# A change to a kernel

A Trainium2 kernel in Tile. Each change is traced through the code before it is run; then its result is given, and at the end why.

## The inputs

From the reference program:

~~~python
kernel_name = 'mk_cond_resid_d4_seqx_r4_c012d0'
~~~

The reference program's inputs, by name, type and shape:

~~~text
x: float32 [64, 64, 512]
itok_B_0_15: int32 [64]
itok_B_0_6: int32 [64]
itok_Bx257_0_4111: int32 [64, 257]
itok_B_37_3939: int32 [64]
itok_B_0_7: int32 [64]
fside_8xS_0: float32 [8, 64]
L0_cond_W: float32 [16, 512, 512]
L0_cond_b: float32 [16, 512]
L1_cond_W: float32 [512, 512]
L1_cond_A: float32 [8, 16, 512]
L1_cond_Bm: float32 [8, 512, 16]
L1_cond_scalings: float32 [8]
L2_cond_Wq: float32 [512, 512]
L2_cond_Wk: float32 [256, 512]
L2_cond_Wv: float32 [256, 512]
L2_cond_Wo: float32 [512, 512]
L2_cond_q_norm_scale: float32 [64]
L2_cond_k_norm_scale: float32 [64]
L2_cond_k_blocks: float32 [4112, 4, 16, 64]
L2_cond_v_blocks: float32 [4112, 4, 16, 64]
L3_cond_weights: float32 [8, 64, 64]
~~~

## The kernel

This version passes the check below. Parts that the changes do not touch are left out, as marked.

~~~python
from contextlib import ExitStack
import numpy as np
import concourse.bacc as bacc
import concourse.bass as bass
import concourse.tile as tile
from concourse import mybir
from concourse._compat import with_exitstack
from concourse.bass_utils import run_bass_kernel_spmd
from concourse.masks import make_identity
F32 = mybir.dt.float32
I32 = mybir.dt.int32
AF = mybir.ActivationFunctionType
ALU = mybir.AluOpType
AX = mybir.AxisListType
PSUM = bass.MemoryType.PSUM
DRAM = bass.MemoryType.DRAM
B, T, D = 64, 64, 512
NTOK = B * T
KC = D // 128
E = 16
NA, RANK = 8, 16
H, G, HD = 8, 4, 64
BLOCK, NBLK, WINDOW = 16, 257, 256
HALF = HD // 2
EPS = 1e-6
THETA = 10000.0
SCALE = 256.0 ** -0.5
NSUB = 8
NR = (WINDOW - 1 + T + BLOCK - 1 + BLOCK - 1) // BLOCK
NW = (T + BLOCK - 1 + BLOCK - 1) // BLOCK
NPOS = WINDOW + T
NM = 2 * WINDOW + T
NEG = -1.0e30
JOLD = (WINDOW - 1 + BLOCK - 1) // BLOCK + 1
OLD = B * JOLD * BLOCK
GROUPS = [1, 1, 2] + [4] * 7
NG = len(GROUPS)
T0 = [sum(GROUPS[:g]) for g in range(NG)]
LATE = 8
NT = NTOK // 128
PI = float(np.pi)
def bc(ap, shape):
    return ap.to_broadcast(list(shape))
@with_exitstack
def body(ctx: ExitStack, tc: tile.TileContext, a: dict, out: bass.AP):
    nc = tc.nc
    V, S, P, TE = nc.vector, nc.scalar, nc.gpsimd, nc.tensor
    dram = ctx.enter_context(tc.tile_pool(name="dram", bufs=1, space=DRAM))
    kvd = dram.tile([OLD + NTOK, 2 * G * HD], F32, name="kvd")
    x2d = dram.tile([NTOK, D], F32, name="x2d")
    maskd = dram.tile([128, NM], F32, name="maskd")
    qTd = dram.tile([NT * 128, 2 * 2 * 2 * T], F32, name="qTd")
# ... lines 53 to 55 left out
    const = ctx.enter_context(tc.tile_pool(name="const", bufs=1))
    ident = const.tile([128, 128], F32, name="ident")
    idxn = const.tile([128, 2, B], I32, name="idxn")
    idxh = const.tile([128, NT], I32, name="idxh")
    tok1 = const.tile([1, 4, B], I32, name="tok1")
    cut = const.tile([1, B], I32, name="cut")
    cidx = const.tile([128, JOLD, BLOCK // 4], I32, name="cidx")
    eye2 = const.tile([128, 64], F32, name="eye2")
    late = ctx.enter_context(tc.tile_pool(name="late", bufs=1))
    wq = late.tile([128, KC, D], F32, name="wq")
    gain = late.tile([128, 2, 2, HALF], F32, name="gain")
    gsw = late.tile([128, 2, 2, HALF], F32, name="gsw")
    epst = late.tile([128, 1], F32, name="epst")
    ring = ctx.enter_context(tc.tile_pool(name="ring", bufs=7, space=PSUM))
    pyp = ctx.enter_context(tc.tile_pool(name="pyp", bufs=1, space=PSUM))
    def bank(name):
        return ring.tile([128, 512], F32, tag="ring", name=name)
    x2s, qrs, trig = {}, {}, {}
    def gains(kind, i, pool, X):
        cg = pool.tile([128, HD], F32, name=f"cg{kind}", bufs=2 if kind else LATE)
        sg = pool.tile([128, HD], F32, name=f"sg{kind}", bufs=2 if kind else LATE)
        for t, gn, tr in ((cg, gain, "cos"), (sg, gsw, "sin")):
            X.tensor_tensor(
                t.rearrange("p (h f) -> p h f", h=2), gn[:, kind],
                bc(trig[tr, i // 8][:, i % 8 : i % 8 + 1, :], [128, 2, HALF]), ALU.mult,
            )
        return cg, sg
    def turned(ps, n, to, pool, X, kind, cg, sg):
        psv = ps[:, : n * HD].rearrange("p (h d) -> p h d", d=HD)
        sq = pool.tile([128, n, HD], F32, name=f"sq{kind}", bufs=2)
        S.activation(sq, psv, AF.Square)
        ss = pool.tile([128, n], F32, name=f"ss{kind}", bufs=2)
        V.tensor_reduce(ss, sq, AX.X, ALU.add)
        S.activation(ss, ss, AF.Sqrt, bias=epst, scale=1.0 / HD)
        yield
        rs = pool.tile([128, n], F32, name=f"rs{kind}")
        V.reciprocal(rs, ss)
        qn = pool.tile([128, n, HD], F32, name=f"qn{kind}", bufs=2)
        V.tensor_tensor(qn, psv, bc(rs[:, :, None], [128, n, HD]), ALU.mult)
        yield
        t2 = sq
        for f in range(2):
            fs, of = slice(f * HALF, (f + 1) * HALF), slice((1 - f) * HALF, (2 - f) * HALF)
            V.tensor_tensor(t2[:, :, fs], qn[:, :, of], bc(sg[:, None, fs], [128, n, HALF]), ALU.mult)
        V.tensor_tensor(qn, qn, bc(cg[:, None, :], [128, n, HD]), ALU.mult)
        X.tensor_tensor(to, qn, t2, ALU.add)
    def product(i, w, name, pool=None):
        ps = pool.tile([128, 512], F32, name="py") if pool else bank(name)
        for c in range(KC):
            TE.matmul(ps, x2s[i][:, c, :], w[:, c, :], start=c == 0, stop=c == KC - 1)
        return ps
    def parts_q(i, pq, X, cs=None):
        qr = late.tile([128, H, HD], F32, name="qr", bufs=2)
        qrs[i] = qr.rearrange("p h d -> p (h d)")
        return turned(pq, H, qr, late, X, 0, *(cs or gains(0, i, late, X)))
    def copies(to, pool, ahead):
        waiting = []
        to = to.rearrange("(p j q r) d -> p j q (r d)", p=128, q=BLOCK // 4, r=2)
        for j in range(JOLD):
            for q in range(BLOCK // 4):
                st = pool.tile([128, 2 * 2 * G * HD], F32, name="st", tag="st")
                P.indirect_dma_start(
                    out=st, out_offset=None, in_=a["kvc"].rearrange("(n r) d -> n (r d)", r=2),
                    in_offset=bass.IndirectOffsetOnAxis(ap=cidx[:, j, q : q + 1], axis=0),
                )
                waiting.append((to[:, j, q], st))
                if len(waiting) > ahead:
                    nc.sync.dma_start(*waiting.pop(0))
                yield
        for w in waiting:
            nc.sync.dma_start(*w)
    def run(parts):
        for _ in parts:
            pass
    def turn_q(i, pool=late):
        qrf = qrs.pop(i)
        pqt = bank("pqt")
        for c in range(KC):
            TE.transpose(pqt[:, c * 128 : (c + 1) * 128], qrf[:, c * 128 : (c + 1) * 128], ident)
        qT = pool.tile([128, 2, 2, 2, T], F32, name="qTs", bufs=2 if pool is late else 4)
        for gp in range(2):
            S.copy(
                qT[:, gp].rearrange("p b h t -> p h b t"),
                pqt[:, gp * 256 : (gp + 1) * 256].rearrange("p (h b t) -> p h b t", h=2, b=2),
            )
        nc.sync.dma_start(
            qTd[i * 128 : (i + 1) * 128, :], qT.rearrange("p g b h t -> p (g b h t)")
        )
    with ExitStack() as pa:
        wp = pa.enter_context(tc.tile_pool(name="wp", bufs=4))
        xp = pa.enter_context(tc.tile_pool(name="xp", bufs=5))
        wk = pa.enter_context(tc.tile_pool(name="wk", bufs=1))
        x1p = pa.enter_context(tc.tile_pool(name="x1p", bufs=8))
        wts = pa.enter_context(tc.tile_pool(name="wts", bufs=1))
        ab = pa.enter_context(tc.tile_pool(name="ab", bufs=2))
        su = pa.enter_context(tc.tile_pool(name="su", bufs=1))
        tt = pa.enter_context(tc.tile_pool(name="tt", bufs=1))
        op = pa.enter_context(tc.tile_pool(name="op", bufs=5))
        nc.sync.dma_start(tok1.rearrange("p k b -> p (k b)"), a["toks"])
        idcol = su.tile([B, 1], I32, name="idcol")
        nc.scalar.dma_start(idcol, a["toks"][:, 0:B].rearrange("o b -> b o"))
        toki = su.tile([128, 4, B], I32, name="toki")
        nc.scalar.dma_start(toki.rearrange("p k b -> p (k b)"), a["toks"].partition_broadcast(128))
        invf = su.tile([128, HALF], F32, name="invf")
        nc.scalar.dma_start(invf, a["invf"].partition_broadcast(128))
        nc.scalar.dma_start(
            gain.rearrange("p k h f -> p (k h f)"), a["gains"].partition_broadcast(128)
        )
        make_identity(nc, ident)
        pidx = su.tile([128, 1], I32, name="pidx")
        P.iota(pidx, pattern=[[0, 1]], base=0, channel_multiplier=1)
        brow = su.tile([B, D], F32, name="brow", tag="valp")
        P.indirect_dma_start(
            out=brow, out_offset=None, in_=a["b0"],
            in_offset=bass.IndirectOffsetOnAxis(ap=idcol[:, 0:1], axis=0),
        )
        xs, w0s, x1s, s0s = {}, {}, {}, {}
        def load_x(i):
            xs[i] = xp.tile([128, KC, 128], F32, name="xt")
            nc.sync.dma_start(xs[i].rearrange("p c t -> p (c t)"), a["xT"][i * 128 : (i + 1) * 128, :])
        def load_w0(i, parts=1, queues=(nc.sync, nc.sync)):
            w0s[i] = []
            for b, queue in zip((2 * i, 2 * i + 1), queues):
                w = wp.tile([128, KC, D], F32, name="w")
                r = queue.value_load(tok1[0:1, 0, b : b + 1], min_val=0, max_val=E - 1)
                for n in range(parts):
                    cs = slice(n * KC // parts, (n + 1) * KC // parts)
                    queue.dma_start(
                        w[:, cs], a["W0"][bass.ds(r, 1)].rearrange("a (c p) o -> p (a c) o", p=128)[:, cs]
                    )
                w0s[i].append(w)
        def load_next(i):
            if i + 2 < NT:
                load_x(i + 2)
                load_w0(i + 2)
        def layer0(i, bias=True):
            p0 = bank("p0")
            for c in range(KC):
                for h in range(2):
                    hs = slice(h * T, (h + 1) * T)
                    TE.matmul(p0[hs, :], xs[i][:, c, hs], w0s[i][h][:, c, :], start=c == 0, stop=c == KC - 1)
            w0s.pop(i)
            s0 = s0s[i] = wk.tile([128, D], F32, name="s0")
            S.copy(s0, p0)
            if bias:
                add_bias(i)
        def add_bias(i):
            x1 = x1s[i] = x1p.tile([128, KC, 128], F32, name="x1")
            for c in range(KC):
                P.tensor_tensor(
                    x1[:, c, :].rearrange("p (b t) -> p b t", t=T),
                    xs[i][:, c, :].rearrange("p (b t) -> p b t", t=T),
                    bc(biasT[:, c, 2 * i : 2 * i + 2, None], [128, 2, T]), ALU.add,
                )
            xs.pop(i)
        def turn0(i):
            x1 = x1s[i]
            s0 = s0s.pop(i)
            pt = bank("pt")
            for c in range(KC):
                TE.transpose(pt[:, c * 128 : (c + 1) * 128], s0[:, c * 128 : (c + 1) * 128], ident)
            V.tensor_tensor(x1, pt.rearrange("p (c t) -> p c t", c=KC), x1, ALU.add)
        w1 = wts.tile([128, KC, D], F32, name="w1")
        wkv = wts.tile([128, KC, D], F32, name="wkv")
        def load_weight(t, name):
            nc.sync.dma_start(t, a[name].rearrange("(c p) f -> p c f", p=128))
        aos, bos = {}, {}
        def load_a(o, qs=range(8)):
            if o not in aos:
                aos[o] = ab.tile([128, 4, 2 * RANK, KC], F32, name="ao")
            ao = aos[o]
            for q in qs:
                b = 8 * o + q
                r = nc.sync.value_load(tok1[0:1, 1, b : b + 1], min_val=0, max_val=NA - 1)
                nc.sync.dma_start(
                    ao[:, q // 2, q % 2 * RANK : (q % 2 + 1) * RANK].rearrange("p r c -> p (r c)"),
                    a["aT"][bass.ds(r, 1)].rearrange("a p f -> p (a f)"),
                )
        def load_b(o):
            bo = ab.tile([128, D + 1], F32, name="bo")
            P.indirect_dma_start(
                out=bo, out_offset=None, in_=a["bmT"],
                in_offset=bass.IndirectOffsetOnAxis(ap=idxb[:, o : o + 1], axis=0),
            )
            bos[o] = bo
        def scale_b(o):
            V.tensor_scalar(bos[o][:, :D], bos[o][:, :D], bos[o][:, D:], None, ALU.mult)
        load_x(0)
        load_w0(0, KC, (nc.sync, nc.scalar))
        load_weight(w1, "w1T")
        load_a(0, range(2))
        load_x(1)
        load_w0(1)
        load_a(0, range(2, 4))
        load_weight(wkv, "wkvT")
        kvi = su.tile([128, 1], I32, name="kvi")
        tabi = su.tile([128, NBLK], I32, name="tabi")
        for h in range(2):
            hs = slice(h * B, (h + 1) * B)
            nc.scalar.dma_start(kvi[hs], a["toks"][:, 3 * B :].rearrange("o b -> b o"))
            nc.scalar.dma_start(tabi[hs], a["tab"])
        pidxf = su.tile([128, 1], F32, name="pidxf")
        V.tensor_copy(pidxf, pidx)
        p64 = su.tile([128, 1], I32, name="p64")
        V.tensor_scalar(p64, pidx, 63, None, ALU.bitwise_and)
        p64f = su.tile([128, 1], F32, name="p64f")
        V.tensor_copy(p64f, p64)
        pos = su.tile([128, NT], F32, name="pos")
        for h in range(2):
            hs = slice(h * 64, (h + 1) * 64)
            V.tensor_scalar(pos[hs], toki[hs, 3, h::2], p64f[hs], None, ALU.add)
        p16 = su.tile([128, 1], I32, name="p16")
        V.tensor_scalar(p16, pidx, 4, None, ALU.logical_shift_right)
        p16f = su.tile([128, 1], F32, name="p16f")
        V.tensor_copy(p16f, p16)
        r16 = su.tile([128, 1], I32, name="r16")
        V.tensor_scalar(r16, pidx, 15, None, ALU.bitwise_and)
        r16f = su.tile([128, 1], F32, name="r16f")
        V.tensor_copy(r16f, r16)
        mine = su.tile([128, 8], F32, name="mine")
        P.iota(mine, pattern=[[1, 8]], base=0, channel_multiplier=0, allow_small_or_imprecise_dtypes=True)
        V.tensor_scalar(mine, mine, p16f, None, ALU.is_equal)
        adf = su.tile([128, 8, 8], F32, name="adf")
        V.tensor_copy(adf.rearrange("p o q -> p (o q)"), toki[:, 1, :])
        V.tensor_tensor(adf, adf, bc(mine[:, None, :], [128, 8, 8]), ALU.mult)
        ado = su.tile([128, 8], F32, name="ado")
        V.tensor_reduce(ado, adf, AX.X, ALU.add)
        idxb = su.tile([128, 8], I32, name="idxb")
        V.tensor_scalar(idxb, ado, float(RANK), r16f, ALU.mult, ALU.add)
        load_b(0)
        own2 = su.tile([128, 2], F32, name="own2")
        odd = su.tile([128, 1], I32, name="odd")
# ... lines 288 to 290 left out
        def rotation(o):
            sh = [128, 8, HALF]
            lo, hi = 8 * o, 8 * o + 8
            def tmp(name, dt=F32):
                t = tt.tile([128, NBLK], dt, name=name, tag=name)
                return t[:, : 8 * HALF].rearrange("p (n f) -> p n f", f=HALF)
            ang = tmp("ang")
            V.tensor_tensor(
                ang, bc(pos[:, lo:hi, None], sh), bc(invf[:, None, :], sh), ALU.mult
            )
            C1 = 6.28125
            C2 = 2.0 * np.pi - C1
            for name, turn, shift in (("sin", 0.0, 0.0), ("cos", 0.25, 0.5 * PI)):
                r = trig[name, o] = late.tile(sh, F32, name=name, bufs=2)
                ni = tmp("ni", I32)
                V.tensor_scalar(ni, ang, 1.0 / (2.0 * np.pi), turn, ALU.mult, ALU.add)
                nf = tmp("nf")
                V.tensor_copy(nf, ni)
                V.scalar_tensor_tensor(r, nf, -C1, ang, ALU.mult, ALU.add)
                V.scalar_tensor_tensor(r, nf, -float(C2), r, ALU.mult, ALU.add)
                if shift:
                    V.tensor_scalar(r, r, shift, None, ALU.add)
                yield
                for cmp, edge, by in ((ALU.is_gt, PI, -2.0 * PI), (ALU.is_lt, -PI, 2.0 * PI)):
                    V.tensor_scalar(nf, r, edge, by, cmp, ALU.mult)
                    V.tensor_tensor(r, r, nf, ALU.add)
                V.tensor_scalar(r, r, 3.1415925, -3.1415925, ALU.min, ALU.max)
                yield
                S.activation(r, r, AF.Sin)
        def scalars():
            V.tensor_scalar(gain, gain, 1.0, None, ALU.add)
            V.tensor_scalar(gain[:, 0], gain[:, 0], SCALE, None, ALU.mult)
            V.tensor_scalar(gsw[:, :, 0, :], gain[:, :, 1, :], -1.0, None, ALU.mult)
            V.tensor_copy(gsw[:, :, 1, :], gain[:, :, 0, :])
            V.memset(epst, EPS)
            V.tensor_tensor(eye2, ident[:, :64], ident[:, 64:], ALU.add)
            scale_b(0)
        io = su.tile([128, NBLK], F32, name="io")
        P.iota(io, pattern=[[1, NBLK]], base=0, channel_multiplier=0,
               allow_small_or_imprecise_dtypes=True)
        io16 = su.tile([128, BLOCK], F32, name="io16")
        P.iota(io16, pattern=[[1, BLOCK]], base=0, channel_multiplier=0,
               allow_small_or_imprecise_dtypes=True)
        oldr = su.tile([128, 3, B], F32, name="old")
        P.iota(oldr, pattern=[[0, 3], [JOLD * BLOCK // 2, B]], base=0, channel_multiplier=0,
               allow_small_or_imprecise_dtypes=True)
        half4 = su.tile([128, BLOCK // 4], F32, name="half4")
        for h in range(2):
            P.iota(half4[h * B : (h + 1) * B], pattern=[[1, BLOCK // 4]], base=h * BLOCK // 4, channel_multiplier=0,
                   allow_small_or_imprecise_dtypes=True)
        hb = B // 2
        tb = su.tile([128, hb], F32, name="tb")
        P.iota(tb, pattern=[[T, hb]], base=1, channel_multiplier=0, allow_small_or_imprecise_dtypes=True)
        def windows():
            ipos = su.tile([128, 3], F32, name="ipos")
            V.tensor_copy(ipos[:, 0:1], pidxf)
            V.tensor_scalar(ipos[:, 1:2], pidx, 128.0, None, ALU.add)
            V.tensor_scalar(ipos[:, 2:3], p64f, 256.0, None, ALU.add)
            V.tensor_scalar(cut, tok1[:, 3, :], -1.0, WINDOW - 1.0, ALU.mult, ALU.add)
            V.tensor_scalar(cut, cut, 0.0, None, ALU.max)
            s0 = su.tile([128, 1], I32, name="s0")
            V.tensor_scalar(s0, kvi, -(WINDOW - 1.0), 0.0, ALU.add, ALU.max)
            s1 = su.tile([128, 1], I32, name="s1")
            V.tensor_scalar(s1, s0, 4, None, ALU.arith_shift_right)
            sf = su.tile([128, 1], F32, name="sf")
            V.tensor_copy(sf, s1)
            so = su.tile([128, 1], I32, name="so")
            V.tensor_scalar(so, s0, BLOCK - 1, None, ALU.bitwise_and)
            bits = su.tile([128, 4], I32, name="bits")
            bitf = su.tile([128, 4], F32, name="bitf")
# ... lines 361 to 365 left out
            w0 = su.tile([128, 1], I32, name="w0")
            V.tensor_scalar(w0, kvi, 4, None, ALU.arith_shift_right)
            wf = su.tile([128, 1], F32, name="wf")
            V.tensor_copy(wf, w0)
            oi = su.tile([128, 1], I32, name="oi")
            V.tensor_scalar(oi, kvi, BLOCK - 1, None, ALU.bitwise_and)
            stat = su.tile([128, NW + 2], F32, name="stat")
            V.tensor_copy(stat[:, NW : NW + 1], oi)
            V.tensor_copy(stat[:, NW + 1 :], so)
            tabf = tt.tile([128, NBLK], F32, name="tabf", tag="tabf")
            V.tensor_copy(tabf, tabi)
            rel = tt.tile([128, NBLK], F32, name="rel", tag="rel")
            wt = su.tile([128, NR], F32, name="wt")
            pick = tt.tile([128, NBLK], F32, name="pick", tag="pick")
# ... lines 380 to 388 left out
            V.scalar_tensor_tensor(
                cidx, bc(wt[:, :JOLD, None], [128, JOLD, BLOCK // 4]), BLOCK / 2.0,
                bc(half4[:, None, :], [128, JOLD, BLOCK // 4]), ALU.mult, ALU.add,
            )
            yield
            ns = NW + 2
            diag = su.tile([B, B, ns], F32, name="diag", tag="big")
            V.tensor_tensor(
                diag, bc(ident[:B, :B, None], [B, B, ns]), bc(stat[:B, None, :], [B, B, ns]), ALU.mult
            )
            ones = su.tile([B, 128], F32, name="ones")
# ... lines 400 to 405 left out
            wo_b = su.tile([128, B], F32, name="wo_b")
            V.tensor_copy(wo_b, psv[:, :, NW + 1])
            nf = NW - 2
            wep = su.tile([128, hb, 2], F32, name="wep")
            wem = su.tile([128, hb, nf], F32, name="wem")
            off = su.tile([128, hb], F32, name="off")
# ... lines 412 to 418 left out
            basm = su.tile([128, hb, nf], F32, name="basm")
# ... lines 420 to 423 left out
            valp = su.tile([128, BLOCK, hb, 2], F32, name="valp", tag="valp")
            both = su.tile([128, 2, BLOCK, hb], F32, name="both", tag="big")
# ... lines 426 to 434 left out
            own = su.tile([128, NR, BLOCK], F32, name="own")
# ... lines 436 to 439 left out
            hit = su.tile([128, BLOCK, 2 * hb], F32, name="hit", tag="big")
            for j in range(NR):
                V.scalar_tensor_tensor(
                    hit, bc(wepf[:, None, :], [128, BLOCK, 2 * hb]), wt[:, j : j + 1], valf,
                    ALU.is_equal, ALU.mult,
                )
                V.tensor_reduce(own[:, j, :], hit, AX.X, ALU.max)
                yield
            mid = su.tile([128, NR], F32, name="mid")
            jn = NR // 3
            for j0 in range(0, NR, jn):
                sm = [128, jn, nf * hb]
                hm = hit.rearrange("p o e -> p (o e)")[:, : jn * nf * hb].rearrange("p (j e) -> p j e", j=jn)
                V.tensor_tensor(hm, bc(wt[:, j0 : j0 + jn, None], sm), bc(wemf[:, None, :], sm), ALU.is_equal)
                V.tensor_tensor(hm, hm, bc(basf[:, None, :], sm), ALU.mult)
                V.tensor_reduce(mid[:, j0 : j0 + jn], hm, AX.X, ALU.max)
                yield
            so = [128, NR, BLOCK]
            full = hit.rearrange("p o e -> p (o e)")[:, : NR * BLOCK].rearrange("p (j o) -> p j o", o=BLOCK)
            V.tensor_tensor(full, bc(mid[:, :, None], so), bc(io16[:, None, :], so), ALU.add)
            V.scalar_tensor_tensor(full, bc(mid[:, :, None], so), 0.0, full, ALU.is_gt, ALU.mult)
            V.tensor_tensor(own, own, full, ALU.max)
            own = own.rearrange("p j o -> p (j o)")
# ... lines 463 to 473 left out
            half2 = su.tile([128, 128], F32, name="half2")
            for h in range(2):
                V.tensor_copy(half2[:, h * 64 : (h + 1) * 64], own[:, 256:NPOS])
            row = su.tile([128, 3, B], I32, name="row")
            for c in range(3):
                V.tensor_scalar(
                    row[:, c, :], wo_b, ipos[:, c : c + 1], JOLD * BLOCK - 1.0, ALU.add, ALU.min
                )
            yield
            part = su.tile([128, 3, B], I32, name="part")
            pfl = su.tile([128, 3, B], F32, name="pfl")
# ... lines 485 to 488 left out
            ):
                V.tensor_scalar(part, row, *ops)
                V.tensor_copy(pfl, part)
                V.scalar_tensor_tensor(oldr, pfl, by, oldr, ALU.mult, ALU.add)
            yield
            for c in range(3):
                yield
                po = bank("pow")
                TE.transpose(po[:, :128], own[:, c * 128 : (c + 1) * 128] if c < 2 else half2, ident)
                oh = su.tile([128, B], F32, name="oh")
                om = su.tile([128, B], F32, name="om")
# ... lines 500 to 505 left out
                if c < 2:
                    V.tensor_tensor(idxn[:, c, :], om, oh, ALU.add)
                else:
                    for h in range(2):
                        hs = slice(h * 64, (h + 1) * 64)
                        V.tensor_tensor(idxh[hs], om[hs, h::2], oh[hs, h::2], ALU.add)
        x2ns = {}
        bg, old, turns, asked, made = windows(), copies(kvd[:OLD], op, 3), {}, [], []
        def layer1(tiles):
            o = tiles[0] // 4
            ps = slice(32 * (tiles[0] % 4), 32 * (tiles[-1] % 4) + 32)
            pxa = bank("pxa")
            for c in range(KC):
                for i in tiles:
                    j = i % 4
                    TE.matmul(
                        pxa[32 * j : 32 * j + 32, :128], aos[o][:, j, :, c], x1s[i][:, c, :],
                        start=c == 0, stop=c == KC - 1,
                    )
            xa = wk.tile([128, 2, T], F32, name="xa", bufs=2)
            V.tensor_tensor(
                xa[ps], pxa[ps, :128].rearrange("p (b t) -> p b t", t=T), bc(own2[ps, :, None], [ps.stop - ps.start, 2, T]),
                ALU.mult,
            )
            if tiles[0] % 4 == 0 and o:
                scale_b(o)
            p1 = {}
            for i in tiles:
                p1[i] = bank("p1")
                for c in range(KC):
                    TE.matmul(p1[i], x1s[i][:, c, :], w1[:, c, :], start=c == 0, stop=False)
                x1s.pop(i)
                if i > 3:
                    next(bg, None)
                    next(old, None)
            for i in tiles:
                js = slice(32 * (i % 4), 32 * (i % 4) + 32)
                TE.matmul(
                    p1[i], xa[js].rearrange("p b t -> p (b t)"), bos[o][js, :D], start=False, stop=True
                )
            for i in tiles:
                x2n = x2ns[i] = wk.tile([128, D], F32, name="x2n", bufs=4)
                S.copy(x2n, p1[i])
                nc.sync.dma_start(x2d[i * 128 : (i + 1) * 128, :], x2n)
        def turn_x2(i):
            x2n, pt = x2ns.pop(i), bank("px2")
            for c in range(KC):
                TE.transpose(pt[:, c * 128 : (c + 1) * 128], x2n[:, c * 128 : (c + 1) * 128], ident)
            x2 = x2s[i] = late.tile([128, KC, 128], F32, name="x2", bufs=LATE)
            S.copy(x2.rearrange("p c t -> p (c t)"), pt)
        def keep_kv(i, pk, X):
            kvn = wk.tile([128, 2 * G * HD], F32, name="kvn", bufs=2)
            to = kvn[:, : G * HD].rearrange("p (h d) -> p h d", d=HD)
            run(turned(pk, G, to, wk, X, 1, *gains(1, i, wk, P)))
            S.copy(kvn[:, G * HD :], pk[:, G * HD :])
            nc.sync.dma_start(kvd[OLD + i * 128 : OLD + (i + 1) * 128], kvn)
        scalars()
        biasT = su.tile([128, KC, B], F32, name="biasT")
        layer0(0, False)
        pb = bank("pb")
        for c in range(KC):
            TE.transpose(pb[:, c * B : (c + 1) * B], brow[:, c * 128 : (c + 1) * 128], ident[:B, :B])
        S.copy(biasT.rearrange("p c b -> p (c b)"), pb[:, : KC * B])
        add_bias(0)
        turn0(0)
        load_next(0)
        load_weight(wq, "wqT")
        load_a(0, range(4, 8))
        for c in range(KC):
            cs = slice(c * 128, (c + 1) * 128)
            V.tensor_tensor(w1[:, c, cs], w1[:, c, cs], ident, ALU.add)
        def far():
            um = su.tile([128, NM], F32, name="um")
            for h in range(2):
                P.iota(um[h * 64 : (h + 1) * 64], pattern=[[1, NM]], base=0, channel_multiplier=-1,
                       allow_small_or_imprecise_dtypes=True)
            V.tensor_scalar(um, um, -0.5 * (WINDOW - 1), None, ALU.add)
            V.tensor_tensor(um, um, um, ALU.mult)
            V.tensor_scalar(um, um, 0.25 * WINDOW * WINDOW, NEG, ALU.is_gt, ALU.mult)
            nc.sync.dma_start(maskd, um)
        tiles = [list(range(t, t + n)) for t, n in zip(T0, GROUPS)]
        def other(i):
            next(bg, None)
            next(bg, None)
            o = (i + 2) // 8
            if 0 < o < NT // 8 and i <= 8 * o + 2:
                next(turns.setdefault(o, rotation(o)), None)
            if i > 3:
                for _ in range(2 - i % 2):
                    next(old, None)
        for g in range(NG - 1):
            layer1(tiles[g])
            if g == 0:
                run(rotation(0))
            elif g == 1:
                far()
            n, m = len(tiles[g]), len(tiles[g + 1])
            for k in range(m):
                i0, i = tiles[g + 1][k], tiles[g][k * n // m] if (k + 1) % (m // n) == 0 else None
                layer0(i0)
                load_next(i0)
                other(i0)
                if i0 % 4 == 1 and i0 // 4 + 1 < NT // 4:
                    load_a(i0 // 4 + 1)
                    load_b(i0 // 4 + 1)
                if i is not None:
                    turn_x2(i)
                q = asked.pop() if asked and i is not None else None
                if q is not None:
                    pq = product(q, wq, "pq")
                turn0(i0)
                if q is not None:
                    run(parts_q(q, pq, P))
                    made.append(q)
                if i is not None:
                    keep_kv(i, product(i, wkv, "pk"), P)
                    if i < NT - LATE:
                        asked.append(i)
                    if len(made) > 1:
                        turn_q(made.pop(0))
        layer1(tiles[-1])
        i = NT - LATE
        run(parts_q(i, product(i, wq, "pq"), P))
        made.append(i)
        cs = {i: gains(0, i, late, P) for i in range(NT - LATE + 1, NT)}
        while len(made) > 1:
            turn_q(made.pop(0))
        for i in tiles[-1]:
            turn_x2(i)
        for i in tiles[-1]:
            keep_kv(i, product(i, wkv, "pk"), V if i == NT - 1 else P)
            next(old, None)
            next(bg, None)
        turn_q(made.pop(0))
        for rest in (bg, old, *turns.values()):
            assert next(rest, "done") == "done"
    kvp = ctx.enter_context(tc.tile_pool(name="kvp", bufs=4))
    bp = ctx.enter_context(tc.tile_pool(name="bp", bufs=2))
    kvs, kTs, mbs, prs, pTs, oTs, qTs, pairs, x3s = {}, {}, {}, {}, {}, {}, {}, {}, {}
    def load_kv(i):
        kv = kvs[i] = kvp.tile([128, 5, 2 * G * HD], F32, name="kv")
        for n in range(5):
            at = idxn[:, n % 2, 2 * i + n // 2 :][:, :1] if n < 4 else idxh[:, i : i + 1]
            P.indirect_dma_start(
                out=kv[:, n, :], out_offset=None, in_=kvd,
                in_offset=bass.IndirectOffsetOnAxis(ap=at, axis=0),
            )
    def after_keys(i):
        seen = bp.tile([1, 1], F32, name="seen")
        P.tensor_copy(seen, kTs[i][0:1, 0, 0:1])
    def load_q(i, queue=nc.sync):
        qT = qTs[i] = bp.tile([128, 2, 2, 2, T], F32, name="qT", bufs=4)
        queue.dma_start(
            qT.rearrange("p g b h t -> p (g b h t)"), qTd[i * 128 : (i + 1) * 128, :]
        )
    def load_mask(i):
        mb = mbs[i] = bp.tile([128, 2, NPOS], F32, name="mb", bufs=3)
        for h in range(2):
            r = nc.sync.value_load(cut[0:1, 2 * i + h : 2 * i + h + 1], min_val=0, max_val=WINDOW - 1)
            if h == 0:
                nc.sync.dma_start(mb[:, 0, :], maskd[:, bass.ds(r, NPOS)])
            else:
                nc.sync.dma_start(mb[:, 1, T:], maskd[:, bass.ds(r, WINDOW)])
                nc.sync.dma_start(mb[:, 1, :T], maskd[:, WINDOW:][:, bass.ds(r, T)])
    def load_pair(i):
        x2n = bp.tile([128, D], F32, name="x2r", bufs=3)
        nc.sync.dma_start(x2n, x2d[i * 128 : (i + 1) * 128, :])
        w3 = bp.tile([128, T + 1], F32, name="w3", bufs=5)
        for h in range(2):
            hs, os_ = slice(h * T, (h + 1) * T), slice((1 - h) * T, (2 - h) * T)
            r = nc.sync.value_load(tok1[0:1, 2, 2 * i + h : 2 * i + h + 1], min_val=0, max_val=NSUB - 1)
            w = a["w3b"][bass.ds(r, 1)].rearrange("a c f -> (a c) f")
            if i % 2 == 0 or i == NT - 1:
                nc.sync.dma_start(w3[hs], w)
            else:
                nc.sync.dma_start(w3[hs, :T], w[:, :T])
                nc.sync.dma_start(w3[os_, T:], w[:, T:])
        pairs[i] = (x2n, w3)
    def add_one(i):
        w3 = pairs[i][1]
        P.tensor_tensor(w3[:, :T], w3[:, :T], eye2, ALU.add)
    def keys(i):
        kv = kvs[i]
        kT = kTs[i] = bp.tile([128, 2, 2 * NPOS], F32, name="kT")
        for gp in range(2):
            pk = bank("pkt")
            for n, c in enumerate((0, 1, 4)):
                TE.transpose(pk[:, n * 128 : (n + 1) * 128], kv[:, c, gp * 128 : (gp + 1) * 128], ident)
            S.copy(kT[:, gp, :384], pk[:, :384])
        pk = bank("pkt")
        for gp in range(2):
            for c in range(2):
                n = 2 * gp + c
                TE.transpose(pk[:, n * 128 : (n + 1) * 128], kv[:, 2 + c, gp * 128 : (gp + 1) * 128], ident)
        S.copy(kT[:, :, 384:], pk.rearrange("p (g n) -> p g n", g=2))
    def scores(i):
        kT, mb, qT = kTs.pop(i), mbs.pop(i), qTs.pop(i)
        pr = bp.tile([128, G, 2 * NPOS], F32, name="pr")
        mx = bp.tile([128, G, 2], F32, name="mx")
        sm = bp.tile([128, G, 2], F32, name="sm")
# ... lines 706 to 725 left out
    def normalise(i, gp):
        pr, sm = prs[i]
        gs = slice(2 * gp, 2 * gp + 2)
        V.reciprocal(sm[:, gs], sm[:, gs])
        for g in (2 * gp, 2 * gp + 1):
            for b2 in range(2):
                p = pr[:, g, b2 * NPOS : (b2 + 1) * NPOS]
                V.tensor_scalar(p, p, sm[:, g, b2 : b2 + 1], None, ALU.mult)
    def turn(i):
        pr, _ = prs.pop(i)
        pT = pTs[i] = bp.tile([128, G + 1, 512], F32, name="pT")
        for g in range(G):
            pt = bank("ppt")
            for n, at in enumerate((0, 128, 384, 512)):
                TE.transpose(pt[:, n * 128 : (n + 1) * 128], pr[:, g, at : at + 128], ident)
            (S.copy if g % 2 else V.tensor_copy)(pT[:, g, :], pt)
        pt = bank("ppt")
        for g in range(G):
            TE.transpose(pt[:, g * 128 : (g + 1) * 128], pr[:, g, 256:384], ident)
        S.copy(pT[:, G, :], pt)
    def attend(i):
        kv, pT = kvs.pop(i), pTs.pop(i)
        oT = oTs[i] = bp.tile([128, KC, 2, T], F32, name="oT")
        po = [bank("po") for _ in range(2)]
        def product(b2, g, rows, n, c, m, start, stop):
            gp, g2 = divmod(g, 2)
            TE.matmul(
                po[b2][g2 * 64 : (g2 + 1) * 64, gp * 128 : (gp + 1) * 128],
                kv[rows, n, (G + g) * HD : (G + g + 1) * HD], pT[rows, c, m * 128 : (m + 1) * 128],
                start=start, stop=stop,
            )
# ... lines 757 to 768 left out
    def project(i, ring=False, parts=1):
        py, oT = bank("py") if ring else pyp.tile([128, 512], F32, name="py"), oTs.pop(i)
        x3 = x3s[i] = bp.tile([128, D], F32, name="x3", bufs=4)
# ... lines 772 to 781 left out
    def last(i):
# ... lines 783 to 789 left out
        for k in range(2):
            x3s.pop(i + k)
            w3 = pairs.pop(i + k)[1]
            res = bp.tile([128, D], F32, name="res", bufs=3)
# ... lines 794 to 800 left out
    def last_one(i, parts):
        x3, w3 = x3s.pop(i), pairs.pop(i)[1]
        for p in range(parts):
            fs = slice(p * D // parts, (p + 1) * D // parts)
            pz = bank("pz")
            for h in range(2):
                hs = slice(h * T, (h + 1) * T)
                TE.matmul(pz[hs, fs], w3[hs, :T], x3[hs, fs], start=True, stop=True)
            res = bp.tile([128, D], F32, name="res", bufs=3)
            S.activation(res[:, fs], pz[:, fs], AF.Identity, bias=w3[:, T:])
            nc.sync.dma_start(out[i * 128 : (i + 1) * 128, fs], res[:, fs])
# ... lines 812 to 815 left out
    parts = {}
    for i in range(NT - LATE + 1, NT - 1):
        pq = product(i, wq, "pq")
        parts[i] = parts_q(i, pq, V, cs[i])
# ... lines 820 to 828 left out
    wo = bp.tile([128, KC, D], F32, name="wo", bufs=1)
# ... lines 830 to 858 left out
        elif s in (2, 3):
# ... lines 860 to 881 left out
):
    n = np.asarray
    def heads(w):
        return n(w).reshape(2, 2, 2, HD, D).transpose(0, 2, 1, 3, 4).reshape(D, D)
    def rows(kv):
        return n(kv).transpose(0, 2, 1, 3).reshape(-1, G * HD)
# ... lines 888 to 912 left out
    for name, v in arrays.items():
        v = np.ascontiguousarray(v)
        in_map[f"in_{name}"] = v
        aps[name] = nc.dram_tensor(f"in_{name}", v.shape, mybir.dt.from_np(v.dtype), kind="ExternalInput").ap()
    out = nc.dram_tensor("out_0", (NTOK, D), F32, kind="ExternalOutput").ap()
# ... lines 918 to 922 left out
~~~

## The check

Each version is built for the chip and then run in the instruction-level simulator with its race detector on. The run must end, and the outputs must be finite and agree with the reference within bounds. A version can fail by a data race, a semaphore race, a deadlock, NaN or inf, wrong values, a read of memory that it has not written, or a refusal by the build. The simulator fills memory that was never written with NaN and refuses most reads of bytes that still belong to an earlier tile. Tile gives a tile its slot at its first write; tiles of one tag take their slots in the order in which the code first writes them, while other ready work may be reordered; a deadlock over slots is found when the kernel is built.

## Change 1, to the kernel above

~~~diff
--- before.py
+++ after.py
@@ -152,18 +152,25 @@
         tt = pa.enter_context(tc.tile_pool(name="tt", bufs=1))
         op = pa.enter_context(tc.tile_pool(name="op", bufs=5))
         nc.sync.dma_start(tok1.rearrange("p k b -> p (k b)"), a["toks"])
-        idcol = su.tile([B, 1], I32, name="idcol")
-        nc.scalar.dma_start(idcol, a["toks"][:, 0:B].rearrange("o b -> b o"))
-        toki = su.tile([128, 4, B], I32, name="toki")
-        nc.scalar.dma_start(toki.rearrange("p k b -> p (k b)"), a["toks"].partition_broadcast(128))
-        invf = su.tile([128, HALF], F32, name="invf")
-        nc.scalar.dma_start(invf, a["invf"].partition_broadcast(128))
-        nc.scalar.dma_start(
-            gain.rearrange("p k h f -> p (k h f)"), a["gains"].partition_broadcast(128)
-        )
         make_identity(nc, ident)
         pidx = su.tile([128, 1], I32, name="pidx")
         P.iota(pidx, pattern=[[0, 1]], base=0, channel_multiplier=1)
+        one = su.tile([1, 128], F32, name="one")
+        V.memset(one, 1.0)
+        tokf = su.tile([1, 4, B], F32, name="tokf")
+        V.tensor_copy(tokf, tok1)
+        ptok = bank("ptok")
+        TE.matmul(ptok[:B, 4 * B : 4 * B + 1], tokf[:, 0, :], one[:, :1], start=True, stop=True)
+        for h in range(2):
+            TE.matmul(
+                ptok[h * B : (h + 1) * B, 4 * B + 1 : 4 * B + 2], tokf[:, 3, :], one[:, :1], start=True, stop=True
+            )
+        TE.matmul(ptok[:, : 4 * B], one, tokf.rearrange("p k b -> p (k b)"), start=True, stop=True)
+        toki = ptok[:, : 4 * B].rearrange("p (k b) -> p k b", k=4)
+        idcol = su.tile([B, 1], I32, name="idcol")
+        V.tensor_copy(idcol, ptok[:B, 4 * B : 4 * B + 1])
+        kvi = su.tile([128, 1], I32, name="kvi")
+        V.tensor_copy(kvi, ptok[:, 4 * B + 1 : 4 * B + 2])
         brow = su.tile([B, D], F32, name="brow", tag="valp")
         P.indirect_dma_start(
             out=brow, out_offset=None, in_=a["b0"],
@@ -174,16 +181,19 @@
             xs[i] = xp.tile([128, KC, 128], F32, name="xt")
             nc.sync.dma_start(xs[i].rearrange("p c t -> p (c t)"), a["xT"][i * 128 : (i + 1) * 128, :])
         def load_w0(i, parts=1, queues=(nc.sync, nc.sync)):
-            w0s[i] = []
-            for b, queue in zip((2 * i, 2 * i + 1), queues):
-                w = wp.tile([128, KC, D], F32, name="w")
-                r = queue.value_load(tok1[0:1, 0, b : b + 1], min_val=0, max_val=E - 1)
-                for n in range(parts):
-                    cs = slice(n * KC // parts, (n + 1) * KC // parts)
-                    queue.dma_start(
-                        w[:, cs], a["W0"][bass.ds(r, 1)].rearrange("a (c p) o -> p (a c) o", p=128)[:, cs]
+            w0s[i] = [wp.tile([128, KC, D], F32, name="w") for _ in range(2)]
+            def row(h):
+                b = 2 * i + h
+                return queues[h].value_load(tok1[0:1, 0, b : b + 1], min_val=0, max_val=E - 1)
+            first = [row(h) for h in range(2)] if parts > 1 else []
+            for n in range(parts):
+                cs = slice(n * KC // parts, (n + 1) * KC // parts)
+                for h in range(2):
+                    r = first[h] if first else row(h)
+                    queues[h].dma_start(
+                        w0s[i][h][:, cs],
+                        a["W0"][bass.ds(r, 1)].rearrange("a (c p) o -> p (a c) o", p=128)[:, cs],
                     )
-                w0s[i].append(w)
         def load_next(i):
             if i + 2 < NT:
                 load_x(i + 2)
@@ -191,11 +201,13 @@
         def layer0(i, bias=True):
             p0 = bank("p0")
             for c in range(KC):
+                if c == KC - 1 and not bias:
+                    turn_bias()
                 for h in range(2):
                     hs = slice(h * T, (h + 1) * T)
                     TE.matmul(p0[hs, :], xs[i][:, c, hs], w0s[i][h][:, c, :], start=c == 0, stop=c == KC - 1)
             w0s.pop(i)
-            s0 = s0s[i] = wk.tile([128, D], F32, name="s0")
+            s0 = s0s[i] = wk.tile([128, D], F32, name="s0", bufs=2)
             S.copy(s0, p0)
             if bias:
                 add_bias(i)
@@ -208,13 +220,17 @@
                     bc(biasT[:, c, 2 * i : 2 * i + 2, None], [128, 2, T]), ALU.add,
                 )
             xs.pop(i)
-        def turn0(i):
+        def turn0(i, parts=1):
             x1 = x1s[i]
             s0 = s0s.pop(i)
             pt = bank("pt")
-            for c in range(KC):
-                TE.transpose(pt[:, c * 128 : (c + 1) * 128], s0[:, c * 128 : (c + 1) * 128], ident)
-            V.tensor_tensor(x1, pt.rearrange("p (c t) -> p c t", c=KC), x1, ALU.add)
+            for n in range(parts):
+                lo, hi = n * KC // parts, (n + 1) * KC // parts
+                for c in range(lo, hi):
+                    TE.transpose(pt[:, c * 128 : (c + 1) * 128], s0[:, c * 128 : (c + 1) * 128], ident)
+                V.tensor_tensor(
+                    x1[:, lo:hi], pt[:, lo * 128 : hi * 128].rearrange("p (c t) -> p c t", t=128), x1[:, lo:hi], ALU.add
+                )
         w1 = wts.tile([128, KC, D], F32, name="w1")
         wkv = wts.tile([128, KC, D], F32, name="wkv")
         def load_weight(t, name):
@@ -248,12 +264,12 @@
         load_w0(1)
         load_a(0, range(2, 4))
         load_weight(wkv, "wkvT")
-        kvi = su.tile([128, 1], I32, name="kvi")
+        invf = su.tile([128, HALF], F32, name="invf")
+        nc.sync.dma_start(invf, a["invf"].partition_broadcast(128))
+        nc.sync.dma_start(gain.rearrange("p k h f -> p (k h f)"), a["gains"].partition_broadcast(128))
         tabi = su.tile([128, NBLK], I32, name="tabi")
         for h in range(2):
-            hs = slice(h * B, (h + 1) * B)
-            nc.scalar.dma_start(kvi[hs], a["toks"][:, 3 * B :].rearrange("o b -> b o"))
-            nc.scalar.dma_start(tabi[hs], a["tab"])
+            nc.sync.dma_start(tabi[h * B : (h + 1) * B], a["tab"])
         pidxf = su.tile([128, 1], F32, name="pidxf")
         V.tensor_copy(pidxf, pidx)
         p64 = su.tile([128, 1], I32, name="p64")
@@ -276,8 +292,9 @@
         P.iota(mine, pattern=[[1, 8]], base=0, channel_multiplier=0, allow_small_or_imprecise_dtypes=True)
         V.tensor_scalar(mine, mine, p16f, None, ALU.is_equal)
         adf = su.tile([128, 8, 8], F32, name="adf")
-        V.tensor_copy(adf.rearrange("p o q -> p (o q)"), toki[:, 1, :])
-        V.tensor_tensor(adf, adf, bc(mine[:, None, :], [128, 8, 8]), ALU.mult)
+        V.tensor_tensor(
+            adf, toki[:, 1, :].rearrange("p (o q) -> p o q", q=8), bc(mine[:, None, :], [128, 8, 8]), ALU.mult
+        )
         ado = su.tile([128, 8], F32, name="ado")
         V.tensor_reduce(ado, adf, AX.X, ALU.add)
         idxb = su.tile([128, 8], I32, name="idxb")
@@ -322,9 +339,9 @@
             V.tensor_scalar(gain[:, 0], gain[:, 0], SCALE, None, ALU.mult)
             V.tensor_scalar(gsw[:, :, 0, :], gain[:, :, 1, :], -1.0, None, ALU.mult)
             V.tensor_copy(gsw[:, :, 1, :], gain[:, :, 0, :])
-            V.memset(epst, EPS)
-            V.tensor_tensor(eye2, ident[:, :64], ident[:, 64:], ALU.add)
-            scale_b(0)
+        V.memset(epst, EPS)
+        V.tensor_tensor(eye2, ident[:, :64], ident[:, 64:], ALU.add)
+        scale_b(0)
         io = su.tile([128, NBLK], F32, name="io")
         P.iota(io, pattern=[[1, NBLK]], base=0, channel_multiplier=0,
                allow_small_or_imprecise_dtypes=True)
@@ -511,6 +528,7 @@
                         V.tensor_tensor(idxh[hs], om[hs, h::2], oh[hs, h::2], ALU.add)
         x2ns = {}
         bg, old, turns, asked, made = windows(), copies(kvd[:OLD], op, 3), {}, [], []
+        held = []
         def layer1(tiles):
             o = tiles[0] // 4
             ps = slice(32 * (tiles[0] % 4), 32 * (tiles[-1] % 4) + 32)
@@ -559,15 +577,15 @@
             run(turned(pk, G, to, wk, X, 1, *gains(1, i, wk, P)))
             S.copy(kvn[:, G * HD :], pk[:, G * HD :])
             nc.sync.dma_start(kvd[OLD + i * 128 : OLD + (i + 1) * 128], kvn)
-        scalars()
         biasT = su.tile([128, KC, B], F32, name="biasT")
+        def turn_bias():
+            pb = bank("pb")
+            for c in range(KC):
+                TE.transpose(pb[:, c * B : (c + 1) * B], brow[:, c * 128 : (c + 1) * 128], ident[:B, :B])
+            S.copy(biasT.rearrange("p c b -> p (c b)"), pb[:, : KC * B])
         layer0(0, False)
-        pb = bank("pb")
-        for c in range(KC):
-            TE.transpose(pb[:, c * B : (c + 1) * B], brow[:, c * 128 : (c + 1) * 128], ident[:B, :B])
-        S.copy(biasT.rearrange("p c b -> p (c b)"), pb[:, : KC * B])
         add_bias(0)
-        turn0(0)
+        turn0(0, 2)
         load_next(0)
         load_weight(wq, "wqT")
         load_a(0, range(4, 8))
@@ -585,8 +603,8 @@
             nc.sync.dma_start(maskd, um)
         tiles = [list(range(t, t + n)) for t, n in zip(T0, GROUPS)]
         def other(i):
-            next(bg, None)
-            next(bg, None)
+            for _ in range(0 if i == 1 else 4 if i == 2 else 2):
+                next(bg, None)
             o = (i + 2) // 8
             if 0 < o < NT // 8 and i <= 8 * o + 2:
                 next(turns.setdefault(o, rotation(o)), None)
@@ -595,9 +613,7 @@
                     next(old, None)
         for g in range(NG - 1):
             layer1(tiles[g])
-            if g == 0:
-                run(rotation(0))
-            elif g == 1:
+            if g == 1:
                 far()
             n, m = len(tiles[g]), len(tiles[g + 1])
             for k in range(m):
@@ -608,21 +624,27 @@
                 if i0 % 4 == 1 and i0 // 4 + 1 < NT // 4:
                     load_a(i0 // 4 + 1)
                     load_b(i0 // 4 + 1)
-                if i is not None:
-                    turn_x2(i)
-                q = asked.pop() if asked and i is not None else None
+                if i is None:
+                    held.append(i0)
+                    continue
+                turn_x2(i)
+                if held:
+                    turn0(held.pop())
+                q = asked.pop() if asked else None
                 if q is not None:
                     pq = product(q, wq, "pq")
                 turn0(i0)
+                if g == 0:
+                    scalars()
+                    run(rotation(0))
                 if q is not None:
                     run(parts_q(q, pq, P))
                     made.append(q)
-                if i is not None:
-                    keep_kv(i, product(i, wkv, "pk"), P)
-                    if i < NT - LATE:
-                        asked.append(i)
-                    if len(made) > 1:
-                        turn_q(made.pop(0))
+                keep_kv(i, product(i, wkv, "pk"), P)
+                if i < NT - LATE:
+                    asked.append(i)
+                if len(made) > 1:
+                    turn_q(made.pop(0))
         layer1(tiles[-1])
         i = NT - LATE
         run(parts_q(i, product(i, wq, "pq"), P))
~~~

### Trace

1. The hunks, in diff order.
- Setup: the idcol, toki, invf and gain loads on `nc.scalar` go. `one` [1,128] and `tokf` [1,4,64] join pool su. `ptok` is a new ring bank written by four matmuls. `toki` becomes a PSUM view, and `idcol` and `kvi` become VectorE copies from `ptok`.
- `load_w0`: both `w` tiles are made first and the chunks alternate between queues.
- `layer0`: `turn_bias()` runs before the last chunk when `bias` is false. Tag s0 in wk gets `bufs=2`.
- `turn0`: optional parts.
- The kvi DMA goes; invf, gain and tabi move to `nc.sync`.
- `adf` reads `toki` directly.
- The last three lines of `scalars` move to setup.
- `held` is added, `turn_bias` is defined, and `turn0(0, 2)` is called.
- `other` steps 0, 4, then 2. The main loop defers `turn0` through `held`, and `scalars()` with `rotation(0)` moves after `turn0(1)`.

2. ptok operands. `tokf[:, 0, :]` is [1,64] and `one[:, :1]` is [1,1], so the output is [64,1] at column 256. The two h products write partitions 0–63 and 64–127 at column 257. The last writes [128,256] at columns 0–255. In total 258 of the bank's 512 fp32 columns are used. Output starts 0 and 64 are legal column positions, and every operand has K=1 at partition 0, so all share one row tile. Each product is an integer times 1.0 in fp32.

3. Do the `start=True` flags destroy earlier columns? The final matmul clears written bits over the whole bank and all quadrants. The Trainium skill's PSUM page says `first_mm` clears bits, not data. All four products are single-matmul groups, so no partial sum is left to lose, and columns 256 and 257 keep their values. No memory without a writer is read: `ptok[:B, 256]` and `ptok[:, 257]` are both fully covered.

4. Readers of `toki`. `pos` reads `toki[hs, 3, h::2]` on VectorE with an SBUF scalar `p64f[hs]`. `adf` has one PSUM tensor and one SBUF broadcast, which respects the limit of one PSUM tensor input. `idcol` and `kvi` convert fp32 integers of `ptok` columns 256 and 257 to I32 in SBUF. No printed GpSimd line or DMA reads `toki`. Lines 288–290 follow `own2` and `odd` and are left out, so nothing is claimed of them.

5. `kvi` check: the old DMA put row 3 on both 64-partition halves. The new h loop places `tokf[:, 3, :]` at partitions 0–63 and 64–127, the same content. `idcol` takes row 0, as `[:, 0:B]` did.

6. Ring slots: seven banks plus one in `pyp` make eight. `ptok` is first, then `p0`, `pb`, `pt`. The last printed reader of `ptok` is `adf`, which depends on `mine` and on no later bank, so its slot returns.

7. `turn_bias` inside layer0(0): does it break p0's open group? The chunk c=3 matmuls come after transposes into `pb`, another bank, so p0's bits stand. `biasT` is made before the call, and `brow` is filled through `idcol`. The chain tok1, tokf, ptok, idcol, brow, pb has no cycle. `brow` shares tag valp with `valp`, which is first written in `windows()`, after brow's transposes in code.

8. `load_w0(0, 4, (sync, scalar))`: `first` holds one register per engine and chunks n=0..3 are slices 0:1 to 3:4. With parts=1, `row(h)` is loaded just before its DMA. First writes are h=0 then h=1, matching creation order, and four `w` slots hold two tiles of i and two of i+1. `load_next(i)` follows `layer0(i)`, as before.

9. `turn0(0, 2)`: n=0 is lo=0, hi=2 with columns 0–255; n=1 is columns 256–511. VectorE's first read and TensorE's next transpose share a bank, and Tile serialises engine pairs within a tensor. All of x1 is covered.

10. `held` by hand. g=0: n=m=1, so i=0. g=1: n=1, m=2; k=0 gives i None and holds 2; k=1 does layer0(3), then turn0(2), turn0(3). g=2: holds 4, then turn0(4), turn0(5); holds 6, then turn0(6), turn0(7). g≥3: n=m=4, nothing is held. At most two s0 tiles live at once, so `bufs=2` suffices: s0(4) needs s0(2)'s slot, already turned. The next `layer1` always finds its x1 finished.

11. The `continue` skips only work that was guarded by `i is not None`, plus `turn0`. The loads `load_next`, `load_a`, `load_b` and `other` stand before it. `asked` is popped under the same condition.

12. Moved producers. `gain`, `gsw` and `trig[.,0]` are first used in `keep_kv(0)`, which follows `scalars()` and `run(rotation(0))` in the g=0 body. `epst` is set at setup. `scale_b(0)` follows `load_b(0)`. `eye2` follows `make_identity`.

13. `other`: is `cidx` still ready for `old`? Before the first `next(old)` at i=4, the bg steps were 2+2+2+2=8; now 0+4+2+2=8. Same count, so each later generator position is unchanged.

14. SBUF in bytes with 32-byte rounding. const 2976; late 50304; wp 32768; xp 10240; x1p 16384; wts 16384; ab 8256; op 20480; wk 22624 (s0 at 4096); tt 6336; printed su 24288 (valp and big 4096 each, um 2304, row, part and pfl 2304, own 1344, tabi and io 2112, one and tokf 1536, the rest small). The sum is 211040. The Trainium skill gives about 208 KiB usable, so about 1800 remain. Growth is 512+1024+2048−1024=2560. Tiles in left-out lines of `windows` could use the remainder, but no printed line exceeds it.

15. The removed scalar-queue loads take their waits with them; the replacements are TensorE and VectorE writes and sync DMAs to tracked tiles, so Tile makes new waits.

16. Weighing: no certain fault appears. The riskiest new access is the read of `ptok` columns 256–257 after a later `start=True` in that bank; it closes because bits and not data are cleared and no group is open. The residual risk is the SBUF margin, which would be a build refusal. The forecast is a pass.

Verdict before the run: it passes the check (chance of passing: 79 in 100).

### Result

The version passed the check. It also gave the right result on a Trainium2 chip.

## Why change 1 passed

A near version read memory that it had not written, or went out of bounds:

~~~text
RuntimeError: Attempt to read data for sbuf tensor cidx_71 (id: 11) accessed memory that's uninitialized
~~~

From that version to this one:

~~~diff
--- before.py
+++ after.py
@@ -604,6 +604,5 @@
         tiles = [list(range(t, t + n)) for t, n in zip(T0, GROUPS)]
         def other(i):
-            if i > 1:
-                next(bg, None)
+            for _ in range(0 if i == 1 else 4 if i == 2 else 2):
                 next(bg, None)
             o = (i + 2) // 8
~~~

The change could most easily have broken the order in which the two generators are emitted. `copies` gathers through `cidx[:, j, q : q + 1]`, while `windows()` writes `cidx` part-way through its yields. Tile derives dependencies from emission order, so a gather emitted before that write has no producer to wait for.

The first `next(old, None)` runs in `other(4)`, after that call's own `bg` steps. The kernel before the change had taken 2+2+2+2 = 8 steps by then. The passing line `for _ in range(0 if i == 1 else 4 if i == 2 else 2):` gives 0+4+2+2 = 8. The near version's `if i > 1:` guards both `next(bg, None)` lines and gives 0+2+2+2 = 6, and its run stopped with `cidx_71` uninitialized. Six steps fail and eight pass, so the write to `cidx` falls in the seventh or the eighth. The message names the tensor, not the reader; the reader is likely the first gather of `copies`, the only printed reader of `cidx`. The 4 at `i == 2` pays back the steps skipped at `i == 1`.

The deciding rule, that the index write must be emitted before the gather, comes from the code and the message.

The trace in hindsight. Step 13 decided it: it asked whether `cidx` was ready and counted 8 `bg` steps before the first `next(old)` in both versions, which is what separates this version from the near one. Step 16 named the `ptok` columns as the riskiest access; the near run shows that the narrower margin was step 13's, with at most one step to spare. Steps 4 and 14 left doubts over unprinted lines (readers of `toki`, further tiles); the pass settles that the build accepts both. The chip result settles that the values come out right there too.

To carry over. When a change redistributes `next()` calls among generators that emit instructions, count the steps taken before the first dependent emission: a consumer emitted before its index is written reads unwritten memory.
